# A change to a kernel

A Trainium2 kernel in Tile for eight cores. Each change is traced through the code before it is run; then its result is given, and at the end why.

## The inputs

From the reference program:

~~~python
kernel_name = 'mk_adj_preln_d1_adj_r2_ff9b28'
_drawn_inputs = setup_float32
def setup_float32(seed: int=0):
    np.random.seed(seed)
    _w = jnp.asarray
    def _rec_inputs():
        import jax
        import jax.numpy as jnp
        _gk = jax.random.key(0)
        x = -0.0005963 + 1.001 * jax.random.normal(jax.random.fold_in(_gk, 1), (2048, 256), jnp.float32)
        _w = (1.0 + jnp.arange(2048, dtype=jnp.float32)) ** (-0.5)
        _w = _w / _w.mean()
        _pij = jnp.clip(0.0078125 * _w[:, None] * _w[None, :], 0.0, 1.0)
        _a = jax.random.uniform(jax.random.fold_in(_gk, 2), (2048, 2048)) < _pij
        _af = _a.astype(jnp.float32)
        adj = _af
        return (x, adj)
    x, adj = _rec_inputs()
    def _L0_gnn_setup():
        import jax, jax.numpy as jnp
        import numpy as np
        N = 3072
        D_IN = 256
        D_OUT = 256
        DENSITY = 0.005
        key = jax.random.key(0)
        ks = jax.random.split(key, 12)
        x = jax.random.normal(ks[0], (N, D_IN), dtype=jnp.float32)
        adj_a = (jax.random.uniform(ks[1], (N, N)) < DENSITY).astype(jnp.float32)
        adj_b = (jax.random.uniform(ks[2], (N, N)) < DENSITY).astype(jnp.float32)
        W_sa = jax.random.normal(ks[3], (D_IN, D_OUT), dtype=jnp.float32) * (1.414 / np.sqrt(D_IN + D_OUT))
        a_sa = jax.random.normal(ks[4], (1, 2 * D_OUT), dtype=jnp.float32) * (1.414 / np.sqrt(1 + 2 * D_OUT))
        stdv = 1.0 / np.sqrt(D_OUT)
        W_gcnb = jax.random.uniform(ks[5], (D_IN, D_OUT), minval=-stdv, maxval=stdv, dtype=jnp.float32)
        b_gcnb = jax.random.uniform(ks[6], (D_OUT,), minval=-stdv, maxval=stdv, dtype=jnp.float32)
        s = 1.0 / np.sqrt(2 * D_IN)
        Wa = jax.random.uniform(ks[7], (1, 2 * D_IN), minval=-s, maxval=s, dtype=jnp.float32)
        ba = jax.random.uniform(ks[8], (1,), minval=-s, maxval=s, dtype=jnp.float32)
        Wb = jax.random.uniform(ks[9], (1, 2 * D_IN), minval=-s, maxval=s, dtype=jnp.float32)
        bb = jax.random.uniform(ks[10], (1,), minval=-s, maxval=s, dtype=jnp.float32)
        return {'x': x, 'adj_a': adj_a, 'adj_b': adj_b, 'W_sa': W_sa, 'a_sa': a_sa, 'W_gcnb': W_gcnb, 'b_gcnb': b_gcnb, 'Wa': Wa, 'ba': ba, 'Wb': Wb, 'bb': bb}
    _L0_gnn_all = _L0_gnn_setup()
    _L0_gnn_in = {k: v for k, v in _L0_gnn_all.items() if k in ('W_sa', 'a_sa', 'W_gcnb', 'b_gcnb', 'Wa', 'ba', 'Wb', 'bb')}
    del _L0_gnn_all
    return {'x': x, 'adj': adj, 'L0_gnn_W_sa': _L0_gnn_in['W_sa'], 'L0_gnn_a_sa': _L0_gnn_in['a_sa'], 'L0_gnn_W_gcnb': _L0_gnn_in['W_gcnb'], 'L0_gnn_b_gcnb': _L0_gnn_in['b_gcnb'], 'L0_gnn_Wa': _L0_gnn_in['Wa'], 'L0_gnn_ba': _L0_gnn_in['ba'], 'L0_gnn_Wb': _L0_gnn_in['Wb'], 'L0_gnn_bb': _L0_gnn_in['bb']}
def setup_float32(seed=0):
    import zlib
    import numpy as np
    out = dict(_drawn_inputs(seed))
    spreads = {}
    factors = {'L0_gnn_W_sa': 2.942, 'L0_gnn_a_sa': 8.0, 'L0_gnn_b_gcnb': 23.426, 'L0_gnn_Wa': 4.262}
    for name, (base, spread) in spreads.items():
        noise = np.random.default_rng([zlib.crc32(name.encode()), seed]).standard_normal(out[name].shape)
        drawn = base * np.exp(spread * noise) if base else spread * noise
        out[name] = jnp.asarray(drawn.astype(out[name].dtype))
    for name, factor in factors.items():
        out[name] = (out[name] * factor).astype(out[name].dtype)
    return out
def setup_inputs():
    return {k: jnp.asarray(v).astype(jnp.bfloat16) for k, v in setup_float32(0).items()}
~~~

## The kernel

This version passes the check below.

~~~python
from concourse import mybir
from concourse.masks import make_identity
from concourse.libnrt import logical_to_physical_core_id, PhysicalAddress, get_dma_mask_from_physical
F32 = mybir.dt.float32
BF = mybir.dt.bfloat16
F16 = mybir.dt.float16
OP = mybir.AluOpType
ACT = mybir.ActivationFunctionType
C8 = ("core_a", "core_b", "hbm")
def input_shard_spec():
    return {"x": (C8, None), "adj": (C8, None)}
def kernel(tc, ins, outs):
    nc = tc.nc
    x, adj, out = ins["x"], ins["adj"], outs[0]
    W_sa, a_sa, W_g, b_g = ins["L0_gnn_W_sa"], ins["L0_gnn_a_sa"], ins["L0_gnn_W_gcnb"], ins["L0_gnn_b_gcnb"]
    Wa, ba, Wb, bb = ins["L0_gnn_Wa"], ins["L0_gnn_ba"], ins["L0_gnn_Wb"], ins["L0_gnn_bb"]
    D = 256
    ET_ = mybir.EngineType
    with tc.sbuf_pool(name="sb", bufs=1) as p, tc.psum_pool(name="rot", bufs=4) as rp, \
            tc.psum_pool(name="acc", bufs=1) as accp, \
            tc.manual_schedule(engines={ET_.PE, ET_.DVE, ET_.Activation, ET_.Pool, ET_.SP}):
        xs = p.tile([128, 2, D], BF, name="xs")
        rows = p.tile([128, 512], BF, name="rows")
        brow = p.tile([128, D + 2], BF, name="brow")
        ones = p.tile([128, 256], BF, name="ones")
        nc.vector.memset(rows[:], 0.0)
        nc.vector.memset(ones[:], 1.0)
        nc.vector.memset(brow[:], 0.0)
        wsa = p.tile([128, 2, D], BF, name="wsa")
        ad = [p.tile([128, 2, 512], BF, name="ad%d" % k) for k in range(4)]
        wg = p.tile([128, 2, D + 2], BF, name="wg")
        av = adj[:, :].rearrange("(t p) j -> p t j", p=128)
        def load_adj(eng, k):
            eng.dma_start(out=ad[k][:], in_=av[:, :, k * 512:(k + 1) * 512])
        bab = p.tile([128, 2], BF, name="bab")
        nc.sync.dma_start(out=xs[:], in_=x[:, :].rearrange("(t p) d -> p t d", p=128))
        nc.scalar.dma_start(out=wsa[:], in_=W_sa[:, :].rearrange("(k p) d -> p k d", p=128))
        nc.gpsimd.dma_start(out=rows[1:2, :], in_=Wa[:, :])
        nc.gpsimd.dma_start(out=rows[2:3, :], in_=Wb[:, :])
        nc.sync.dma_start(out=wg[:, :, 0:D], in_=W_g[:, :].rearrange("(k p) d -> p k d", p=128))
        nc.scalar.dma_start(out=rows[0:1, :], in_=a_sa[:, :])
        load_adj(nc.sync, 0)
        load_adj(nc.sync, 1)
        nc.sync.dma_start(out=brow[0:1, 0:D], in_=b_g[:].unsqueeze(0))
        load_adj(nc.sync, 2)
        load_adj(nc.sync, 3)
        nc.sync.dma_start(out=bab[:, 0:1], in_=ba[:].unsqueeze(0).to_broadcast([128, 1]))
        nc.sync.dma_start(out=bab[:, 1:2], in_=bb[:].unsqueeze(0).to_broadcast([128, 1]))
        ident = p.tile([128, 128], BF, name="ident")
        make_identity(nc, ident[:])
        lneps = p.tile([128, 1], F32, name="lneps")
        nc.vector.memset(lneps[:], -11.512925464970229)
        sq = p.tile([128, 1], F32, name="sq")
        nc.scalar.activation(sq[:], lneps[:], ACT.Exp)
        ve = p.tile([128, 2], F32, name="ve")
        mhalf = p.tile([128, 2], F32, name="mhalf")
        nc.vector.memset(mhalf[:], -0.5)
        ones16 = p.tile([128, 128], F16, name="ones16")
        nc.vector.memset(ones16[:], 1.0)
        oall = p.tile([128, 2, 8, 256], BF, name="oall")
        gall = [p.tile([128, 8, D + 2], BF, name="gall%d" % t) for t in range(2)]
        wall = [p.tile([128, 8, D + 2], BF, name="wall%d" % t) for t in range(2)]
        srall = p.tile([128, 8, 2], F32, name="srall")
        y = p.tile([128, 2, D], BF, name="y")
        gw = [p.tile([128, D + 2], BF, name="gw%d" % t) for t in range(2)]
        hw = [p.tile([128, D + 2], BF, name="hw%d" % t) for t in range(2)]
        PA = [accp.tile([128, D + 2], F32, name="PA%d" % i) for i in range(2)]
        EH = [accp.tile([128, D + 2], F32, name="EH%d" % i) for i in range(2)]
        def bank(shape, dt, name):
            return rp.tile(shape, dt, name=name, tag="rot")
        def warm(n):
            for _ in range(n):
                nc.tensor.matmul(EH[0][:, 0:256], ones[:, 0:128], ones[:], start=True, stop=True)
        with tc.collective(replica_groups=[list(range(8))], shared_outs=[srall[:], gall[0][:], gall[1][:], wall[0][:], wall[1][:], oall[:]], sems=11) as cc:
            s = cc.sems
            def gather(dst, src, sem):
                inc = cc.remote_dma_broadcast_einops(dst[:], src[:], remote_sem=sem, repeat="R p f -> S p R f")
                cc.wait_inc(sem, inc, acquire=[dst[:]])
            st = p.tile([128, 2, 6], F32, name="st")
            mv = p.tile([128, 2, 2], F32, name="mv")
            rstd = p.tile([128, 2], F32, name="rstd")
            h = [p.tile([128, D], BF, name="h%d" % t) for t in range(2)]
            xh = p.tile([128, 2, D], F32, name="xh")
            for t in range(2):
                nc.vector.bn_stats(st[:, t, :], xs[:, t, :])
            for t in range(2):
                nc.vector.bn_aggr(mv[:, t, :], st[:, t, :])
            nc.gpsimd.tensor_scalar_add(ve[:], mv[:, :, 1], 1e-5)
            nc.gpsimd.tensor_tensor(rstd[:], ve[:], mhalf[:], op=OP.pow)
            nc.gpsimd.tensor_scalar_add(xh[:, 0], xs[:, 0], 0.5)
            for t in range(2):
                nc.vector.tensor_scalar(h[t][:], xs[:, t, :], mv[:, t, 0:1], 0.0, op0=OP.subtract, op1=OP.max)
            warm(10)
            wsaT = p.tile([128, 2, D], BF, name="wsaT")
            pw = bank([128, 2, D], BF, "pw")
            for k in range(2):
                for ko in range(2):
                    nc.tensor.transpose(pw[:, ko, k * 128:(k + 1) * 128], wsa[:, k, ko * 128:(ko + 1) * 128], ident[:])
            nc.scalar.copy(wsaT[:], pw[:])
            pq = EH[1][:, 8:20].rearrange("p (q e) -> p q e", q=4)
            for q in range(4):
                nc.tensor.matmul(pq[:, q, :], rows[:, q * 128:(q + 1) * 128], ident[:, 0:3], start=True, stop=True)
            acol = p.tile([128, 2, 2], BF, name="acol")
            nc.vector.tensor_copy(acol[:], EH[1][:, 8:20].rearrange("p (s k e) -> p s k e", s=2, k=2)[:, :, :, 0])
            adT = p.tile([128, 2, 8, 256], BF, name="adT")
            Q = p.tile([128, 2, 8, 256], BF, name="Q")
            pts = {}
            def adj_t(k, rs=(0, 1)):
                pt = pts[k] if k in pts else bank([128, 2, 2, 256], BF, "pt")
                for r in rs:
                    for t in range(2):
                        for ih in range(2):
                            c = (r * 2 + t) * 128
                            nc.tensor.transpose(pt[:, t, r, ih * 128:(ih + 1) * 128], ad[k][:, ih, c:c + 128], ident[:])
                pts[k] = pt
            def adj_evac(k, on_act):
                sl = adT[:, :, 2 * k:2 * k + 2, :]
                (nc.scalar.copy if on_act else nc.vector.tensor_copy)(sl, pts[k][:])
            def adj_mask(k, n):
                nc.vector.tensor_scalar(Q[:, :, 2 * k:2 * k + 2 * n, :], adT[:, :, 2 * k:2 * k + 2 * n, :], 0.0, None, op0=OP.not_equal)
            hT = p.tile([128, 2, 256], BF, name="hT")
            wc = p.tile([128, 2, 4], BF, name="wc")
            pwl = EH[1][:, 0:4].rearrange("p (k s) -> p k s", k=2)
            prow = EH[0][:, 0:8].rearrange("p (t n) -> p t n", t=2)
            def h_transpose(t):
                ph = bank([128, 2, 128], BF, "ph")
                for k in range(2):
                    nc.tensor.transpose(ph[:, k, :], h[t][:, k * 128:(k + 1) * 128], ident[:])
                return ph
            ph0 = h_transpose(0)
            ph1 = h_transpose(1)
            warm(1)
            nc.vector.tensor_copy(wg[:, :, D:D + 2], pq[:, 0:2, 1:3])
            nc.vector.tensor_copy(wc[:, :, 2:4], pq[:, 2:4, 1:3])
            nc.vector.tensor_copy(hT[:, :, 0:128], ph0[:])
            nc.vector.tensor_copy(hT[:, :, 128:256], ph1[:])
            pgw = []
            def g_part(t):
                t_ = bank([128, D + 2], F32, "pgw%d" % t)
                for k in range(2):
                    nc.tensor.matmul(t_[:], hT[:, k, t * 128:(t + 1) * 128], wg[:, k, :], start=(k == 0), stop=(k == 1))
                nc.scalar.activation(gw[t][:], t_[:], ACT.Copy, scale=rstd[:, t:t + 1])
            for k in range(2):
                for ko in range(2):
                    nc.tensor.matmul(pwl[:, k, :], wsaT[:, ko, k * 128:(k + 1) * 128], acol[:, :, ko], start=(ko == 0), stop=(ko == 1))
            nc.vector.tensor_copy(wc[:, :, 0:2], pwl)
            g_part(0)
            for t in range(2):
                for k in range(2):
                    nc.tensor.matmul(prow[:, t, :], hT[:, k, t * 128:(t + 1) * 128], wc[:, k, :], start=(t == 0 and k == 0), stop=(t == 1 and k == 1))
            sr = p.tile([128, 2], F32, name="sr")
            nc.vector.tensor_tensor(sr[:], prow[:, :, 1], rstd[:], op=OP.mult)
            dg = p.tile([128, 2, 128], F16, name="dg")
            for t in range(2):
                nc.vector.tensor_scalar(dg[:, t, :], ident[:], prow[:, t, 0:1], rstd[:, t:t + 1], op0=OP.mult, op1=OP.mult)
            own = p.tile([128, 2, 4], F32, name="own")
            nc.vector.tensor_tensor(own[:], prow, rstd[:].unsqueeze(2).to_broadcast([128, 2, 4]), op=OP.mult)
            g_part(1)
            for ih in range(2):
                nc.tensor.matmul(PA[ih][:], ones[:, 0:128], brow[:], start=True, stop=False)
            adj_t(0, (0,))
            psl = EH[1][:, 0:256]
            for t in range(2):
                nc.tensor.matmul(psl[:, t * 128:(t + 1) * 128], ones16[:], dg[:, t, :], start=True, stop=True)
            adj_t(0, (1,))
            fb = p.tile([128, 2], BF, name="fb")
            nc.scalar.activation(fb[:], sr[:], ACT.Exp, scale=-0.01)
            eps = p.tile([128, 2], F32, name="eps")
            nc.scalar.activation(eps[:], own[:, :, 0], ACT.Exp, scale=0.01, bias=lneps[:])
            adj_evac(0, True)
            adj_t(1)
            SL = p.tile([128, 256], F16, name="SL")
            nc.vector.tensor_copy(SL[:], psl)
            gather(srall, sr, s[6])
            gather(gall[0], gw[0], s[7])
            gather(gall[1], gw[1], s[8])
            ff = p.tile([128, 2], F32, name="ff")
            nc.gpsimd.tensor_tensor(ff[:], fb[:], rstd[:], op=OP.mult)
            for t in range(2):
                nc.gpsimd.tensor_copy(hw[t][:, D:D + 2], fb[:, t:t + 1].to_broadcast([128, 2]))
            M = p.tile([128, 2, 8, 256], F16, name="M")
            X = p.tile([128, 2, 8, 256], BF, name="X")
            ET = p.tile([128, 2, 8, 256], BF, name="ET")
            def m_part(t, rs):
                for r in rs:
                    nc.vector.tensor_scalar(M[:, t, r, :], SL[:], srall[:, r, t:t + 1], 0.0, op0=OP.add, op1=OP.max)
            def x_part(t, rs, i0=0, i1=256):
                gs = slice(rs[0], rs[-1] + 1)
                nc.scalar.activation(X[:, t, gs, i0:i1], M[:, t, gs, i0:i1], ACT.Exp, scale=-0.99)
            def tt_part(eng, t, rs, ih):
                gs, ii = slice(rs[0], rs[-1] + 1), slice(ih * 128, ih * 128 + 128)
                eng.tensor_tensor(ET[:, t, gs, ii], X[:, t, gs, ii], Q[:, t, gs, ii], op=OP.mult)
            def a_part(t, rs, stop=False):
                for r in rs:
                    for ih in range(2):
                        nc.tensor.matmul(PA[ih][:], adT[:, t, r, ih * 128:(ih + 1) * 128], gall[t][:, r, :],
                                         start=False, stop=(stop and r == rs[-1]))
            def e_part(ih, t, rs, start=False, stop=False):
                for r in rs:
                    nc.tensor.matmul(EH[ih][:], ET[:, t, r, ih * 128:(ih + 1) * 128], wall[t][:, r, :],
                                     start=(start and r == rs[0]), stop=(stop and r == rs[-1]))
                    if start and r == rs[0]:
                        for e in range(2):
                            nc.tensor.matmul(EH[ih][:, D:D + 1], ident[:], eph[:, e, ih:ih + 1], start=False, stop=False)
            G0, G1, GA = range(0, 4), range(4, 8), range(8)
            adj_t(2)
            phw = bank([128, 2, D], F32, "phw")
            for t in range(2):
                for k in range(2):
                    nc.tensor.matmul(phw[:, t, :], hT[:, k, t * 128:(t + 1) * 128], wsa[:, k, :], start=(t == 0 and k == 0), stop=(t == 1 and k == 1))
            adj_t(3)
            adj_evac(2, True)
            m_part(0, G0)
            adj_evac(1, False)
            m_part(0, G1)
            nc.scalar.activation(hw[0][:, 0:D], phw[:, 0, :], ACT.Copy, scale=ff[:, 0:1])
            nc.scalar.activation(hw[1][:, 0:D], phw[:, 1, :], ACT.Copy, scale=ff[:, 1:2])
            x_part(0, GA, 0, 128)
            adj_evac(3, True)
            for t in range(2):
                nc.gpsimd.tensor_tensor(own[:, t, 2:4], own[:, t, 2:4], bab[:], op=OP.add)
            eph = p.tile([128, 2, 2], BF, name="eph")
            nc.gpsimd.tensor_copy(eph[:, 0, :], eps[:])
            nc.gpsimd.tensor_tensor(eph[:, 1, :], eps[:], eph[:, 0, :], op=OP.subtract)
            nc.gpsimd.tensor_scalar_add(xh[:, 1], xs[:, 1], 0.5)
            gather(wall[0], hw[0], s[9])
            gather(wall[1], hw[1], s[10])
            adj_mask(0, 2)
            tt_part(nc.gpsimd, 0, G0, 0)
            m_part(1, G0)
            x_part(1, G0)
            tt_part(nc.gpsimd, 1, G0, 0)
            m_part(1, G1)
            x_part(1, G1, 0, 128)
            adj_mask(2, 1)
            adj_mask(3, 1)
            tt_part(nc.gpsimd, 1, G0, 1)
            tt_part(nc.vector, 0, G1, 0)
            a_part(0, range(6))
            a_part(1, range(6))
            a_part(0, range(6, 8))
            a_part(1, range(6, 8), stop=True)
            e_part(0, 0, G0, start=True)
            gl = p.tile([128, 2, 2], F32, name="gl")
            gt = p.tile([128, 2, 2], F32, name="gt")
            gate = p.tile([128, 2, 2], F32, name="gate")
            z1 = p.tile([128, 2, D], F32, name="z1")
            for ih in range(2):
                nc.vector.tensor_tensor(gl[:, ih, :], PA[ih][:, D:D + 2], own[:, ih, 2:4], op=OP.add)
            nc.scalar.activation(gt[:], gl[:], ACT.Tanh, scale=0.5)
            x_part(0, G0, 128, 256)
            x_part(0, G1, 128, 256)
            x_part(1, G1, 128, 256)
            tt_part(nc.gpsimd, 1, G1, 1)
            tt_part(nc.vector, 1, G1, 0)
            nc.vector.tensor_scalar(gate[:], gt[:], 0.5, 0.5, op0=OP.mult, op1=OP.add)
            gm = p.tile([128, 2, 4], F32, name="gm")
            nc.vector.tensor_scalar_max(gm[:, :, 0], gate[:, :, 0], 1e-20)
            tt_part(nc.vector, 0, G0, 1)
            nc.vector.reciprocal(gm[:, :, 2], gm[:, :, 0])
            nc.vector.tensor_scalar_mul(gm[:, :, 1], gm[:, :, 0], 0.5)
            nc.vector.tensor_tensor(gm[:, :, 3], gate[:, :, 1], gm[:, :, 2], op=OP.mult)
            tt_part(nc.vector, 0, G1, 1)
            for ih in range(2):
                nc.scalar.activation(z1[:, ih, :], PA[ih][:, 0:D], ACT.Copy, scale=gm[:, ih, 3:4])
            e_part(0, 0, G1)
            e_part(0, 1, G0)
            e_part(0, 1, G1, stop=True)
            e_part(1, 0, G0, start=True)
            e_part(1, 0, G1)
            e_part(1, 1, G0)
            e_part(1, 1, G1, stop=True)
            rden = p.tile([128, 2], F32, name="rden")
            z = p.tile([128, 2, D], F32, name="z")
            th = p.tile([128, 2, D], F32, name="th")
            for ih in range(2):
                nc.vector.reciprocal(rden[:, ih:ih + 1], EH[ih][:, D:D + 1])
                for c in (slice(0, 128), slice(128, 256)):
                    nc.vector.scalar_tensor_tensor(z[:, ih, c], EH[ih][:, c], rden[:, ih:ih + 1], z1[:, ih, c], op0=OP.mult, op1=OP.add)
                    nc.scalar.activation(th[:, ih, c], z[:, ih, c], ACT.Tanh, scale=gm[:, ih, 1:2])
                for c in (slice(0, 128), slice(128, 256)):
                    nc.vector.scalar_tensor_tensor(y[:, ih, c], th[:, ih, c], 0.5, xh[:, ih, c], op0=OP.mult, op1=OP.add)
            ov = out[:, :].rearrange("(r t p) d -> p t r d", r=8, t=2)
            pieces = [(0, 0, 64, nc.sync), (0, 64, 128, nc.scalar)] + \
                     [(1, 0, 32, nc.sync), (1, 32, 64, nc.scalar), (1, 64, 96, nc.sync), (1, 96, 128, nc.sync)]
            for arm in tc.SwitchCoreId([ET_.Pool, ET_.SP, ET_.Activation], n=128):
                rank = arm.logical % 8
                phys = [logical_to_physical_core_id(arm.logical - rank + r, arm.node_id_4, trn_type="TRN2") for r in range(8)]
                dst = PhysicalAddress.from_phys(phys[0], node_id=arm.node_id_4)
                for n, (ih, p0, p1, eng) in enumerate(pieces):
                    if rank:
                        cc.remote_dma(oall[p0:p1, ih, rank], y[p0:p1, ih], remote_sem=s[n], pid=dst.pnc, routing_id=dst.rid,
                                      dma_engine_mask=get_dma_mask_from_physical(arm.pa.phys, phys[0]))
                    else:
                        tot = sum(bin(get_dma_mask_from_physical(q, phys[0])).count("1") for q in phys[1:])
                        cc.wait_inc(s[n], tot, acquire=[oall[p0:p1, ih]])
                        eng.dma_start(out=ov[p0:p1, ih, 1:8], in_=oall[p0:p1, ih, 1:8])
            for ih in range(2):
                nc.gpsimd.dma_start(out=ov[:, ih, 0], in_=y[:, ih])
~~~

## The check

Each version is built for the chip and then run in the instruction-level simulator with its race detector on. The run must end, and the outputs must be finite and agree with the reference within bounds. A version can fail by a data race, a semaphore race, a deadlock, NaN or inf, wrong values, a read of memory that it has not written, or a refusal by the build. The simulator fills memory that was never written with NaN and refuses most reads of bytes that still belong to an earlier tile. Tile gives a tile its slot at its first write; tiles of one tag take their slots in the order in which the code first writes them, while other ready work may be reordered; a deadlock over slots is found when the kernel is built.

## Change 1, to the kernel above

~~~diff
--- before.py
+++ after.py
@@ -71,7 +71,7 @@
         def warm(n):
             for _ in range(n):
                 nc.tensor.matmul(EH[0][:, 0:256], ones[:, 0:128], ones[:], start=True, stop=True)
-        with tc.collective(replica_groups=[list(range(8))], shared_outs=[srall[:], gall[0][:], gall[1][:], wall[0][:], wall[1][:], oall[:]], sems=11) as cc:
+        with tc.collective(replica_groups=[list(range(8))], shared_outs=[srall[:], gall[0][:], gall[1][:], wall[0][:], wall[1][:], oall[:]], sems=12) as cc:
             s = cc.sems
             def gather(dst, src, sem):
                 inc = cc.remote_dma_broadcast_einops(dst[:], src[:], remote_sem=sem, repeat="R p f -> S p R f")
@@ -171,9 +171,9 @@
             adj_t(1)
             SL = p.tile([128, 256], F16, name="SL")
             nc.vector.tensor_copy(SL[:], psl)
-            gather(srall, sr, s[6])
-            gather(gall[0], gw[0], s[7])
-            gather(gall[1], gw[1], s[8])
+            gather(srall, sr, s[7])
+            gather(gall[0], gw[0], s[8])
+            gather(gall[1], gw[1], s[9])
             ff = p.tile([128, 2], F32, name="ff")
             nc.gpsimd.tensor_tensor(ff[:], fb[:], rstd[:], op=OP.mult)
             for t in range(2):
@@ -195,13 +195,15 @@
                     for ih in range(2):
                         nc.tensor.matmul(PA[ih][:], adT[:, t, r, ih * 128:(ih + 1) * 128], gall[t][:, r, :],
                                          start=False, stop=(stop and r == rs[-1]))
-            def e_part(ih, t, rs, start=False, stop=False):
+            def e_part(ih, t, rs, parts, start=False, stop=False):
                 for r in rs:
-                    nc.tensor.matmul(EH[ih][:], ET[:, t, r, ih * 128:(ih + 1) * 128], wall[t][:, r, :],
-                                     start=(start and r == rs[0]), stop=(stop and r == rs[-1]))
-                    if start and r == rs[0]:
-                        for e in range(2):
-                            nc.tensor.matmul(EH[ih][:, D:D + 1], ident[:], eph[:, e, ih:ih + 1], start=False, stop=False)
+                    for part in parts:
+                        dst, cols = (EH[ih][:, 0:130], slice(128, D + 2)) if part == 0 else (EB[ih][:], slice(0, 128))
+                        nc.tensor.matmul(dst, ET[:, t, r, ih * 128:(ih + 1) * 128], wall[t][:, r, cols],
+                                         start=(start and r == rs[0]), stop=(stop and r == rs[-1]))
+                        if start and r == rs[0] and part == 0:
+                            for e in range(2):
+                                nc.tensor.matmul(EH[ih][:, 128:129], ident[:], eph[:, e, ih:ih + 1], start=False, stop=False)
             G0, G1, GA = range(0, 4), range(4, 8), range(8)
             adj_t(2)
             phw = bank([128, 2, D], F32, "phw")
@@ -223,8 +225,8 @@
             nc.gpsimd.tensor_copy(eph[:, 0, :], eps[:])
             nc.gpsimd.tensor_tensor(eph[:, 1, :], eps[:], eph[:, 0, :], op=OP.subtract)
             nc.gpsimd.tensor_scalar_add(xh[:, 1], xs[:, 1], 0.5)
-            gather(wall[0], hw[0], s[9])
-            gather(wall[1], hw[1], s[10])
+            gather(wall[0], hw[0], s[10])
+            gather(wall[1], hw[1], s[11])
             adj_mask(0, 2)
             tt_part(nc.gpsimd, 0, G0, 0)
             m_part(1, G0)
@@ -240,7 +242,11 @@
             a_part(1, range(6))
             a_part(0, range(6, 8))
             a_part(1, range(6, 8), stop=True)
-            e_part(0, 0, G0, start=True)
+            EB = [bank([128, 128], F32, "EB%d" % i) for i in range(2)]
+            def e_half(ih):
+                e_part(ih, 0, GA, (0, 1), start=True)
+                e_part(ih, 1, GA, (0,), stop=True)
+                e_part(ih, 1, GA, (1,), stop=True)
             gl = p.tile([128, 2, 2], F32, name="gl")
             gt = p.tile([128, 2, 2], F32, name="gt")
             gate = p.tile([128, 2, 2], F32, name="gate")
@@ -249,40 +255,43 @@
                 nc.vector.tensor_tensor(gl[:, ih, :], PA[ih][:, D:D + 2], own[:, ih, 2:4], op=OP.add)
             nc.scalar.activation(gt[:], gl[:], ACT.Tanh, scale=0.5)
             x_part(0, G0, 128, 256)
+            tt_part(nc.vector, 1, G1, 0)
+            gm = p.tile([128, 2, 4], F32, name="gm")
+            nc.vector.tensor_scalar(gate[:], gt[:], 0.5, 0.5, op0=OP.mult, op1=OP.add)
+            nc.vector.tensor_scalar_max(gm[:, :, 0], gate[:, :, 0], 1e-20)
+            nc.vector.reciprocal(gm[:, :, 2], gm[:, :, 0])
+            nc.vector.tensor_tensor(gm[:, :, 3], gate[:, :, 1], gm[:, :, 2], op=OP.mult)
+            nc.vector.tensor_scalar_mul(gm[:, :, 1], gm[:, :, 0], 0.5)
+            tt_part(nc.vector, 0, G0, 1)
+            nc.scalar.activation(z1[:, 0, :], PA[0][:, 0:D], ACT.Copy, scale=gm[:, 0, 3:4])
             x_part(0, G1, 128, 256)
             x_part(1, G1, 128, 256)
             tt_part(nc.gpsimd, 1, G1, 1)
-            tt_part(nc.vector, 1, G1, 0)
-            nc.vector.tensor_scalar(gate[:], gt[:], 0.5, 0.5, op0=OP.mult, op1=OP.add)
-            gm = p.tile([128, 2, 4], F32, name="gm")
-            nc.vector.tensor_scalar_max(gm[:, :, 0], gate[:, :, 0], 1e-20)
-            tt_part(nc.vector, 0, G0, 1)
-            nc.vector.reciprocal(gm[:, :, 2], gm[:, :, 0])
-            nc.vector.tensor_scalar_mul(gm[:, :, 1], gm[:, :, 0], 0.5)
-            nc.vector.tensor_tensor(gm[:, :, 3], gate[:, :, 1], gm[:, :, 2], op=OP.mult)
-            tt_part(nc.vector, 0, G1, 1)
-            for ih in range(2):
-                nc.scalar.activation(z1[:, ih, :], PA[ih][:, 0:D], ACT.Copy, scale=gm[:, ih, 3:4])
-            e_part(0, 0, G1)
-            e_part(0, 1, G0)
-            e_part(0, 1, G1, stop=True)
-            e_part(1, 0, G0, start=True)
-            e_part(1, 0, G1)
-            e_part(1, 1, G0)
-            e_part(1, 1, G1, stop=True)
+            nc.scalar.activation(z1[:, 1, :], PA[1][:, 0:D], ACT.Copy, scale=gm[:, 1, 3:4])
             rden = p.tile([128, 2], F32, name="rden")
             z = p.tile([128, 2, D], F32, name="z")
             th = p.tile([128, 2, D], F32, name="th")
+            halves = (slice(128, 256), slice(0, 128))
+            def z_part(ih, part):
+                c = halves[part]
+                src = EB[ih][:] if part else EH[ih][:, 0:128]
+                nc.vector.scalar_tensor_tensor(z[:, ih, c], src, rden[:, ih:ih + 1], z1[:, ih, c], op0=OP.mult, op1=OP.add)
+                nc.scalar.activation(th[:, ih, c], z[:, ih, c], ACT.Tanh, scale=gm[:, ih, 1:2])
+            def y_part(ih, part):
+                c = halves[part]
+                nc.vector.scalar_tensor_tensor(y[:, ih, c], th[:, ih, c], 0.5, xh[:, ih, c], op0=OP.mult, op1=OP.add)
             for ih in range(2):
-                nc.vector.reciprocal(rden[:, ih:ih + 1], EH[ih][:, D:D + 1])
-                for c in (slice(0, 128), slice(128, 256)):
-                    nc.vector.scalar_tensor_tensor(z[:, ih, c], EH[ih][:, c], rden[:, ih:ih + 1], z1[:, ih, c], op0=OP.mult, op1=OP.add)
-                    nc.scalar.activation(th[:, ih, c], z[:, ih, c], ACT.Tanh, scale=gm[:, ih, 1:2])
-                for c in (slice(0, 128), slice(128, 256)):
-                    nc.vector.scalar_tensor_tensor(y[:, ih, c], th[:, ih, c], 0.5, xh[:, ih, c], op0=OP.mult, op1=OP.add)
+                e_half(ih)
+                nc.vector.reciprocal(rden[:, ih:ih + 1], EH[ih][:, 128:129])
+                z_part(ih, 0)
+                if ih == 0:
+                    tt_part(nc.vector, 0, G1, 1)
+                z_part(ih, 1)
+                y_part(ih, 0)
+                y_part(ih, 1)
             ov = out[:, :].rearrange("(r t p) d -> p t r d", r=8, t=2)
-            pieces = [(0, 0, 64, nc.sync), (0, 64, 128, nc.scalar)] + \
-                     [(1, 0, 32, nc.sync), (1, 32, 64, nc.scalar), (1, 64, 96, nc.sync), (1, 96, 128, nc.sync)]
+            pieces = [(0, 0, 32, nc.sync), (0, 32, 96, nc.scalar), (0, 96, 128, nc.sync),
+                      (1, 0, 32, nc.sync), (1, 32, 64, nc.scalar), (1, 64, 96, nc.sync), (1, 96, 128, nc.scalar)]
             for arm in tc.SwitchCoreId([ET_.Pool, ET_.SP, ET_.Activation], n=128):
                 rank = arm.logical % 8
                 phys = [logical_to_physical_core_id(arm.logical - rank + r, arm.node_id_4, trn_type="TRN2") for r in range(8)]
~~~

### Trace

1. Hunks in the diff's order.
 - `sems=11` becomes 12.
 - The gathers of `srall` and `gall` move from `s[6..8]` to `s[7..9]`.
 - `e_part` gains `parts`. Part 0 writes `EH[ih][:, 0:130]` from `wall` columns 128..257, and part 1 writes `EB[ih]` from columns 0..127. The `eph` seed moves to `EH` column 128.
 - The gathers of `wall` move to `s[10]` and `s[11]`.
 - `EB` is two new tiles of tag "rot", each [128, 128] F32, and `e_half` is new.
 - The gate arithmetic, `z1`, `x_part` and `tt_part` calls are reordered on DVE and ACT.
 - `tt_part(nc.vector, 0, G1, 1)` moves inside the final loop.
 - `z_part` and `y_part` replace the inner loops.
 - `pieces` grows from six to seven, with a 32..96 piece and the last one on `nc.scalar`.

2. Semaphores. `enumerate(pieces)` gives n = 0..6, so the pieces use `s[0]`..`s[6]`. The gathers use 7, 8, 9, 10 and 11. With 12 semaphores every index exists and none has two users. In the old numbering `s[6]` belonged to `srall`; that gather is now on `s[7]`, so piece 6 does not meet its increments.

3. Piece coverage. For ih=0 the ranges are 0..32, 32..96 and 96..128; for ih=1 they are four ranges of 32. Each covers 128 partitions once. Does the expected count still match? `tot` adds the popcounts of the masks of ranks 1..7, and each sender calls `cc.remote_dma` with that same mask once per n. Sender and receiver walk the same list, so counts per n correspond. Sizes of 32 and 64 partitions were both present; only the start of 32 for a 64-partition range is new, and it is a slice along dim 0. Every piece reads `y`, which the loop before it has finished writing for both ih.

4. Column mapping. `wall` row layout is 0..255 for data and 256, 257 for the two copies of `fb`. Part 0 slice is `slice(128, D + 2)`, that is 130 columns, into `EH[ih][:, 0:130]`, also 130. Thus `EH` columns 0..127 hold d = 128..255, and column 128 holds the denominator. The reciprocal reads `EH[ih][:, 128:129]`, and `eph` is added to the same column. `halves[0]` is 128..256 with source `EH[ih][:, 0:128]`; `halves[1]` is 0..128 with source `EB[ih][:]`. Values line up, and `z1`, `xh` and `y` are indexed by the same `c`.

5. Accumulation flags for ih=0.
 - First trip, t=0, r=0, part 0: start on the EH bank.
 - Two `eph` matmuls follow with start False onto column 128, where bits are set, so they add.
 - Part 1, r=0: start on `EB[0]`. Could this clear EH's bits? The Trainium skill's PSUM page confines a `first_mm` to the bank containing the output. Tiles in PSUM are padded to one bank, so EB and EH are separate banks.
 - Middle trip, r=4: both parts with start False add.
 - r=7 of t=0: stop False, since `stop` was not passed.
 - t=1: part 0 over r=0..7, stop at 7; then part 1 over r=0..7, stop at 7.
 
 Each column receives 16 products, and the denominator also receives the two seeds. The old code also accumulated 16 products.

6. Rotating slots. First writes of the tag run pw, ph0, ph1, pgw0, pgw1, pt0, pt1, pt2, phw, pt3, EB0, EB1. PA and EH take four banks and "rot" takes four, eight in total, unchanged. The four tiles first written before EB0 and EB1 are pt1, pt2, phw and pt3. Is a release stuck behind EB? pt1's last reader is `adj_evac(1, False)` on DVE, and pt2's is `adj_evac(2, True)` on ACT; both stand before any instruction that needs EB. phw and pt3 are likewise drained by ACT earlier. EB0 is written in `e_half(0)` and EB1 in `e_half(1)`, matching creation order. No slot cycle arises.

7. Who writes ET before PE reads it? `e_half(0)` reads columns 0..127: t=0 G0 from Pool, t=0 G1 from DVE, t=1 G0 from Pool, t=1 G1 from DVE by `tt_part(nc.vector, 1, G1, 0)`. All four are written earlier in the code. `e_half(1)` reads columns 128..255: t=0 G0 on DVE, t=1 G0 and G1 on Pool, and t=0 G1 by the moved `tt_part`. That last call sits in the ih=0 trip, before `e_half(1)` in the ih=1 trip, so the dependency is traced as a read after that write.

8. Can the fixed engine orders form a cycle? The engines are under `tc.manual_schedule`.
 - DVE: gl, tt(1,G1,0), gate and gm, tt(0,G0,1), rden0, z(0,0), tt(0,G1,1), z(0,1), y(0,0), y(0,1), rden1 and so on.
 - ACT: gt, x(0,G0), z1[0], x(0,G1), x(1,G1), z1[1], then the th calls.
 - PE: `e_half(0)`, then `e_half(1)`.
 
 gate waits on gt, which waits on gl, which waits on the a_parts. tt(1,G1,0) needs X columns 0..127 of G1, produced by `x_part(1, G1, 0, 128)` before gt. tt(0,G0,1) needs x(0,G0), ahead of z1[0] on ACT. z1[0] needs `gm[:, :, 3]`, which DVE computes before tt(0,G0,1). rden0 needs only `e_half(0)`, whose inputs precede it. tt(0,G1,1) needs x(0,G1), which is behind z1[0] only. `e_half(1)` needs that tt and Pool's tt(1,G1,1), which follows x(1,G1). Every arrow points to something earlier, so no cycle is found.

9. gm columns. Column 0 is written before columns 2 and 1 read it; column 3 reads column 2 after the reciprocal. z1 reads column 3 and tanh reads column 1; both are written beforehand. `gate` is read after its write.

10. PSUM conflicts. While DVE reads EH[0], PE may write EB[0], a different bank. While DVE reads EB[0], PE may write EH[1] or EB[1]. ACT reads `PA[0]` for z1[0] after gl and the a_parts, through the gm dependency. DVE's neighbours then touch SBUF only. The old contents of EH, `prow` and `psl`, were read by `sr`, `dg`, `own` and `SL`, within the same tiles, and Tile serializes same-bank pairs of engines within a tensor.

11. Operand legality. `scalar_tensor_tensor` takes EB or EH from PSUM and z1 from SBUF, one PSUM tensor only. The moving operand is 130 or 128 bf16 columns, under 512. The local `dst` in `e_part` does not clash with the later `dst`. `EB`, `halves` and `eph` are all bound before the first call. The moved piece on `nc.scalar` is a plain DMA from an engine already in the switch list.

12. Weighing. The riskiest new access is PE's writing of `EB[ih]` into recycled "rot" banks and DVE's reading of them; it closes by `adj_evac(1, False)`, `adj_evac(2, True)` and ACT's reads of phw and pt3 draining the former tiles, and by `e_half(ih)` standing before both `z_part` calls. The internal placement of the `wait_inc` instructions is not printed, though their order is consistent with the seven pieces. No fault was found, so the forecast is that the version passes.

Verdict before the run: it passes the check (chance of passing: 90 in 100).

### Result

The version passed the check.

## Why change 1 passed

A near version read memory that it had not written, or went out of bounds:

~~~text
concourse.bass_interp.WorkerFailure: Worker process crashed during simulation: 2 (exit code 1), 3 (exit code 1), 4 (exit code 1), 6 (exit code 1), 8 (exit code 1)
Worker 2 raised RuntimeError: Attempt to read data for sbuf tensor ET_282 (id: 55) accessed memory that's uninitialized
(The other workers' errors are in this exception's `raised`, and on stderr.)
~~~

From that version to this one:

~~~diff
--- before.py
+++ after.py
@@ -244,5 +244,5 @@
             a_part(1, range(6, 8), stop=True)
             EB = [bank([128, 128], F32, "EB%d" % i) for i in range(2)]
-            for ih in range(2):
+            def e_half(ih):
                 e_part(ih, 0, GA, (0, 1), start=True)
                 e_part(ih, 1, GA, (0,), stop=True)
@@ -282,4 +282,5 @@
                 nc.vector.scalar_tensor_tensor(y[:, ih, c], th[:, ih, c], 0.5, xh[:, ih, c], op0=OP.mult, op1=OP.add)
             for ih in range(2):
+                e_half(ih)
                 nc.vector.reciprocal(rden[:, ih:ih + 1], EH[ih][:, 128:129])
                 z_part(ih, 0)
~~~

The part of `ET` that is written last in code order is one eighth of it: t=0, G1, columns 128..255. Its only writer is the moved `tt_part(nc.vector, 0, G1, 1)`, which now sits inside the final loop under `if ih == 0:`. Its reader is `e_part(ih, 0, GA, (0, 1), start=True)` with ih=1, which takes `ET[:, t, r, 128:256]` for r=4..7.

The passing version defines `e_half(ih)` and calls it at the top of each trip. The code order is therefore `e_half(0)`, the ih=0 work with the `tt_part`, then `e_half(1)`, so the write precedes the read and Tile can make PE wait for it.

The near version ran `for ih in range(2):` around the `e_part` calls right after `EB`. Both halves were traced before several `tt_part` calls that fill `ET`, so no earlier write existed to wait for. Its run stopped with "Attempt to read data for sbuf tensor ET_282 (id: 55) accessed memory that's uninitialized". The message names `ET` but not the slice. In code order the first read without an earlier writer stood already in ih=0, at t=1, G1, columns 0..127, whose writer `tt_part(nc.vector, 1, G1, 0)` also came after that loop.

The deciding rule comes from the code and the message: a consumer is ordered only behind writers that the code places before it.

On a chip. No chip run of this version is shown, and a pass in the simulator leaves that open.

The trace in hindsight. The forecast was right. Step 7 decided it: it lists the four writers for each half and places `tt_part(nc.vector, 0, G1, 1)` before `e_half(1)`.

Step 8 is false where it says x(0,G1) is "behind z1[0] only": on ACT it also follows `x_part(0, G0, 128, 256)` and the `gt` activation. Step 10 is false where it says "DVE's neighbours then touch SBUF only": the first reciprocal reads `EH[0]` and need not wait for `z1[0]`. `PA[0]` is another bank, so no conflict follows.

Step 12 ranks the `EB` banks as the riskiest access, while the near run failed on `ET`. It is false where it speaks of `wait_inc` instructions whose placement is open: here that call executes nothing and only declares a count, for which this core's later reads and writes of the `acquire` buffers wait. The pass settles the slot doubt at the build and the semaphore doubt in the simulator.

To carry over. When a change moves a producer later or gathers consumers into a loop, list for each consumer trip the call that writes every slice it reads, and check that the call stands earlier in code order.
